# DLRM tower kernel: start-up order of the on-chip table lookups, hand-off granularity between the first top layer and its ReLU, and placement of the upper layers at the end of the batch

A Trainium2 kernel in raw Bass, reviewed for correctness before it was run.

## The reference

~~~python
import numpy as np
import jax
import jax.numpy as jnp
def _softmax(x, axis=-1):
    return jax.nn.softmax(x, axis=axis)
def _gelu(x):
    return jax.nn.gelu(x, approximate=True)
def _silu(x):
    return jax.nn.silu(x)
def _sigmoid(x):
    return jax.nn.sigmoid(x)
def _layernorm(x, axis=-1, eps=1e-05):
    m = jnp.mean(x, axis=axis, keepdims=True)
    v = jnp.var(x, axis=axis, keepdims=True)
    return (x - m) / jnp.sqrt(v + eps)
def _scatter_add(tgt, idx, src, axis=0):
    return tgt.at[idx].add(src)
def _segment_sum(src, seg, n):
    return jax.ops.segment_sum(src, seg, n)
kernel_name = 'mk_dlrm_tower_d1_rec_r8_e22437'
def setup_inputs(seed: int=0):
    np.random.seed(seed)
    _w = jnp.asarray
    def _rec_inputs():
        import jax
        import jax.numpy as jnp
        _tk = jax.random.key(seed)
        ids = jnp.stack([jax.random.randint(jax.random.fold_in(_tk, 200 + f), (2048,), 0, v, jnp.int32) for f, v in enumerate([12500, 12500, 1250, 125000, 12500, 12500, 1250, 12500, 1000, 1000, 1000, 1000, 12500, 1250, 12500, 1000, 1000, 1000, 1000, 1000, 12500, 12500, 1250, 1000, 1000, 1000])], axis=1)
        tbl_0 = 0.05 * jax.random.normal(jax.random.fold_in(_tk, 500 + 0), (12500, 128), jnp.float32)
        tbl_1 = 0.05 * jax.random.normal(jax.random.fold_in(_tk, 500 + 1), (12500, 128), jnp.float32)
        tbl_2 = 0.05 * jax.random.normal(jax.random.fold_in(_tk, 500 + 2), (1250, 128), jnp.float32)
        tbl_3 = 0.05 * jax.random.normal(jax.random.fold_in(_tk, 500 + 3), (125000, 128), jnp.float32)
        tbl_4 = 0.05 * jax.random.normal(jax.random.fold_in(_tk, 500 + 4), (12500, 128), jnp.float32)
        tbl_5 = 0.05 * jax.random.normal(jax.random.fold_in(_tk, 500 + 5), (12500, 128), jnp.float32)
        tbl_6 = 0.05 * jax.random.normal(jax.random.fold_in(_tk, 500 + 6), (1250, 128), jnp.float32)
        tbl_7 = 0.05 * jax.random.normal(jax.random.fold_in(_tk, 500 + 7), (12500, 128), jnp.float32)
        tbl_8 = 0.05 * jax.random.normal(jax.random.fold_in(_tk, 500 + 8), (1000, 128), jnp.float32)
        tbl_9 = 0.05 * jax.random.normal(jax.random.fold_in(_tk, 500 + 9), (1000, 128), jnp.float32)
        tbl_10 = 0.05 * jax.random.normal(jax.random.fold_in(_tk, 500 + 10), (1000, 128), jnp.float32)
        tbl_11 = 0.05 * jax.random.normal(jax.random.fold_in(_tk, 500 + 11), (1000, 128), jnp.float32)
        tbl_12 = 0.05 * jax.random.normal(jax.random.fold_in(_tk, 500 + 12), (12500, 128), jnp.float32)
        tbl_13 = 0.05 * jax.random.normal(jax.random.fold_in(_tk, 500 + 13), (1250, 128), jnp.float32)
        tbl_14 = 0.05 * jax.random.normal(jax.random.fold_in(_tk, 500 + 14), (12500, 128), jnp.float32)
        tbl_15 = 0.05 * jax.random.normal(jax.random.fold_in(_tk, 500 + 15), (1000, 128), jnp.float32)
        tbl_16 = 0.05 * jax.random.normal(jax.random.fold_in(_tk, 500 + 16), (1000, 128), jnp.float32)
        tbl_17 = 0.05 * jax.random.normal(jax.random.fold_in(_tk, 500 + 17), (1000, 128), jnp.float32)
        tbl_18 = 0.05 * jax.random.normal(jax.random.fold_in(_tk, 500 + 18), (1000, 128), jnp.float32)
        tbl_19 = 0.05 * jax.random.normal(jax.random.fold_in(_tk, 500 + 19), (1000, 128), jnp.float32)
        tbl_20 = 0.05 * jax.random.normal(jax.random.fold_in(_tk, 500 + 20), (12500, 128), jnp.float32)
        tbl_21 = 0.05 * jax.random.normal(jax.random.fold_in(_tk, 500 + 21), (12500, 128), jnp.float32)
        tbl_22 = 0.05 * jax.random.normal(jax.random.fold_in(_tk, 500 + 22), (1250, 128), jnp.float32)
        tbl_23 = 0.05 * jax.random.normal(jax.random.fold_in(_tk, 500 + 23), (1000, 128), jnp.float32)
        tbl_24 = 0.05 * jax.random.normal(jax.random.fold_in(_tk, 500 + 24), (1000, 128), jnp.float32)
        tbl_25 = 0.05 * jax.random.normal(jax.random.fold_in(_tk, 500 + 25), (1000, 128), jnp.float32)
        _rk = jax.random.fold_in(_tk, 7)
        r_dense_features = -0.000520686 + 1.00062 * jax.random.normal(jax.random.fold_in(_rk, 101), (2048, 128), jnp.float32)
        W_top1 = 0.0405887 * jax.random.normal(jax.random.fold_in(_tk, 801), (607, 512), jnp.float32)
        W_top2 = 0.0441942 * jax.random.normal(jax.random.fold_in(_tk, 802), (512, 256), jnp.float32)
        W_top3 = 0.0625 * jax.random.normal(jax.random.fold_in(_tk, 803), (256, 1), jnp.float32)
        b_top1 = jnp.zeros((512,), jnp.float32)
        b_top2 = jnp.zeros((256,), jnp.float32)
        return (r_dense_features, ids, tbl_0, tbl_1, tbl_2, tbl_3, tbl_4, tbl_5, tbl_6, tbl_7, tbl_8, tbl_9, tbl_10, tbl_11, tbl_12, tbl_13, tbl_14, tbl_15, tbl_16, tbl_17, tbl_18, tbl_19, tbl_20, tbl_21, tbl_22, tbl_23, tbl_24, tbl_25, W_top1, b_top1, W_top2, b_top2, W_top3)
    r_dense_features, ids, tbl_0, tbl_1, tbl_2, tbl_3, tbl_4, tbl_5, tbl_6, tbl_7, tbl_8, tbl_9, tbl_10, tbl_11, tbl_12, tbl_13, tbl_14, tbl_15, tbl_16, tbl_17, tbl_18, tbl_19, tbl_20, tbl_21, tbl_22, tbl_23, tbl_24, tbl_25, W_top1, b_top1, W_top2, b_top2, W_top3 = _rec_inputs()
    def _L0_rec_setup():
        import jax, jax.numpy as jnp
        import numpy as np
        F = 26
        N = F + 1
        _TRIU_I, _TRIU_J = np.triu_indices(N, k=1)
        key = jax.random.key(seed)
        k1, k2 = jax.random.split(key)
        B, D = (2048, 128)
        dense_features = jax.random.normal(k1, (B, D), dtype=jnp.float32)
        sparse_features = jax.random.normal(k2, (B, F, D), dtype=jnp.float32)
        return {'dense_features': dense_features, 'sparse_features': sparse_features}
    _L0_rec_all = _L0_rec_setup()
    _L0_rec_in = {k: v for k, v in _L0_rec_all.items() if k in ()}
    del _L0_rec_all
    return {'r_dense_features': r_dense_features, 'ids': ids, 'tbl_0': tbl_0, 'tbl_1': tbl_1, 'tbl_2': tbl_2, 'tbl_3': tbl_3, 'tbl_4': tbl_4, 'tbl_5': tbl_5, 'tbl_6': tbl_6, 'tbl_7': tbl_7, 'tbl_8': tbl_8, 'tbl_9': tbl_9, 'tbl_10': tbl_10, 'tbl_11': tbl_11, 'tbl_12': tbl_12, 'tbl_13': tbl_13, 'tbl_14': tbl_14, 'tbl_15': tbl_15, 'tbl_16': tbl_16, 'tbl_17': tbl_17, 'tbl_18': tbl_18, 'tbl_19': tbl_19, 'tbl_20': tbl_20, 'tbl_21': tbl_21, 'tbl_22': tbl_22, 'tbl_23': tbl_23, 'tbl_24': tbl_24, 'tbl_25': tbl_25, 'W_top1': W_top1, 'b_top1': b_top1, 'W_top2': W_top2, 'b_top2': b_top2, 'W_top3': W_top3}
def reference(r_dense_features, ids, tbl_0, tbl_1, tbl_2, tbl_3, tbl_4, tbl_5, tbl_6, tbl_7, tbl_8, tbl_9, tbl_10, tbl_11, tbl_12, tbl_13, tbl_14, tbl_15, tbl_16, tbl_17, tbl_18, tbl_19, tbl_20, tbl_21, tbl_22, tbl_23, tbl_24, tbl_25, W_top1, b_top1, W_top2, b_top2, W_top3):
    import jax
    import jax.numpy as jnp
    def _L0_rec_ref(dense_features, sparse_features):
        import jax, jax.numpy as jnp
        import numpy as np
        F = 26
        N = F + 1
        _TRIU_I, _TRIU_J = np.triu_indices(N, k=1)
        combined = jnp.concatenate([dense_features[:, None, :], sparse_features], axis=1)
        interactions = jnp.einsum('bnd,bmd->bnm', combined, combined)
        interactions_flat = interactions[:, _TRIU_I, _TRIU_J]
        return jnp.concatenate([dense_features, interactions_flat], axis=1)
    e = jnp.stack([tbl_0[ids[:, 0]], tbl_1[ids[:, 1]], tbl_2[ids[:, 2]], tbl_3[ids[:, 3]], tbl_4[ids[:, 4]], tbl_5[ids[:, 5]], tbl_6[ids[:, 6]], tbl_7[ids[:, 7]], tbl_8[ids[:, 8]], tbl_9[ids[:, 9]], tbl_10[ids[:, 10]], tbl_11[ids[:, 11]], tbl_12[ids[:, 12]], tbl_13[ids[:, 13]], tbl_14[ids[:, 14]], tbl_15[ids[:, 15]], tbl_16[ids[:, 16]], tbl_17[ids[:, 17]], tbl_18[ids[:, 18]], tbl_19[ids[:, 19]], tbl_20[ids[:, 20]], tbl_21[ids[:, 21]], tbl_22[ids[:, 22]], tbl_23[ids[:, 23]], tbl_24[ids[:, 24]], tbl_25[ids[:, 25]]], axis=1)
    z = _L0_rec_ref(r_dense_features, e)
    z = z.reshape(z.shape[0], -1)
    h = jnp.concatenate([z, r_dense_features], axis=1)
    h = jnp.maximum(h @ W_top1 + b_top1, 0.0)
    h = jnp.maximum(h @ W_top2 + b_top2, 0.0)
    y = h @ W_top3
    return y
_drawn_inputs = setup_inputs
def setup_inputs(seed=0):
    import zlib
    import numpy as np
    out = dict(_drawn_inputs(seed))
    spreads = {'b_top1': (0.0, 0.1), 'b_top2': (0.0, 0.1)}
    factors = {}
    for name, (base, spread) in spreads.items():
        noise = np.random.default_rng([zlib.crc32(name.encode()), seed]).standard_normal(out[name].shape)
        drawn = base * np.exp(spread * noise) if base else spread * noise
        out[name] = jnp.asarray(drawn.astype(out[name].dtype))
    for name, factor in factors.items():
        out[name] = (out[name] * factor).astype(out[name].dtype)
    return out
~~~

## The kernel before

This version passed the check below.

~~~python
import numpy as np
import concourse.bass as bass
from concourse import mybir
from contextlib import ExitStack
P = 128
D = 128
TABLES = 26
FEATURES = TABLES + 1
SLOT = 28
LOOKED = [8, 9, 10, 11, 15, 16, 17, 18]
GATHERED = [k for k in range(TABLES) if k not in LOOKED]
LOOKS = len(LOOKED)
HALF = LOOKS // 2
STAGED = LOOKS - 2
PARTS = 8
GROUP_OF = 4
GROUPS = -(-len(GATHERED) // GROUP_OF)
STEPS = 2
AT_LAYER = [1, 2, 3]
IN_QUADRANT = P // STEPS // 4
SHIFTS = (FEATURES - 1) // 2
CHUNK_I = 9
CHUNKS = FEATURES // CHUNK_I
CHUNK_ROWS = CHUNK_I * SHIFTS
BANK = 512
H1 = 512
H2 = 256
L1 = H1 // P
L2 = H2 // P
def tables_of(group):
    return GATHERED[group * GROUP_OF:(group + 1) * GROUP_OF]
def runs_of(some_tables):
    runs = []
    for n, k in enumerate(some_tables):
        if runs and runs[-1][1] + runs[-1][2] == k:
            runs[-1][2] += 1
        else:
            runs.append([n, k, 1])
    return runs
def looks_after(m, u, group):
    looks = [(m + 1, r) for r in range(LOOKS // 2)] if u else [(m, r) for r in range(LOOKS // 2, LOOKS)]
    if isinstance(m, int) and m + u == 0:
        looks = [(0, r) for r in range(1, LOOKS)]
    return [look for n, look in enumerate(looks) if n * (GROUPS - 1) // len(looks) == group]
def build(nc, dense_t, ids, look_ids_rows, tables, w1_dense, w1_pairs, b1, w2, b2, w3, y):
    fp32, fp32r, int32 = mybir.dt.float32, mybir.dt.float32r, mybir.dt.int32
    ALU = mybir.AluOpType
    ACT = mybir.ActivationFunctionType
    batch = ids.shape[0]
    tiles = batch // P
    assert batch % (2 * P) == 0 and tiles >= 6
    look_rows = tables[LOOKED[0]].shape[0] // PARTS
    assert all(tables[k].shape[0] == look_rows * PARTS for k in LOOKED)
    assert look_rows <= P and look_rows * PARTS <= 4096 and 2 <= LOOKS <= 8 and LOOKS % 2 == 0
    assert FEATURES < 32 and batch <= FEATURES * P
    ctx = ExitStack()
    with ctx:
        def sbuf(name, shape, dt=fp32):
            return ctx.enter_context(nc.sbuf_tensor(name, shape, dt))
        def psum(name, shape):
            return ctx.enter_context(nc.psum_tensor(name, shape, fp32))
        def sem(name):
            return ctx.enter_context(nc.semaphore(name))
        rows = [sbuf(f"rows{u}", [P, len(GATHERED), D]) for u in range(2)]
        index = [sbuf(f"index{u}", [P, TABLES], int32) for u in range(2)]
        turned = sbuf("turned", [D, 2, P, SLOT])
        grams = [sbuf(f"grams{u}", [P, FEATURES, P]) for u in range(2)]
        pairs = [sbuf(f"pairs{u}", [P, CHUNKS, P]) for u in range(2)]
        hidden1 = sbuf("hidden1", [P, L1, P])
        hidden2 = sbuf("hidden2", [P, L2, P])
        y_row = grams[0][32:33].rearrange("p a b -> p (a b)")[:, 0:batch]
        dense_sb = sbuf("dense_sb", [D, batch])
        identity = sbuf("identity", [P, P])
        look_ids = sbuf("look_ids", [P, LOOKS, 2 * P], int32)
        row_number = sbuf("row_number", [P, PARTS], int32)
        table_high = sbuf("table_high", [P, LOOKS, PARTS, D], fp32r)
        table_low = sbuf("table_low", [P, LOOKS, PARTS, D], fp32r)
        looked_sb = sbuf("looked_sb", [D, STAGED, 2 * P])
        match = [sbuf(f"match{b}", [P, PARTS, 2 * P], fp32r) for b in range(2)]
        w1_dense_two = sbuf("w1_dense_two", [D, 2, H1])
        w1_dense_sum = w1_dense_two[:, 0, :]
        w1_pairs_sb = sbuf("w1_pairs_sb", [CHUNK_ROWS, CHUNKS, H1])
        w2_sb = sbuf("w2_sb", [P, L1, H2])
        w3_sb = sbuf("w3_sb", [P, L2])
        b1_sb = sbuf("b1_sb", [P, L1])
        b2_sb = sbuf("b2_sb", [P, L2])
        scratch = [nc.dram_tensor(f"scratch{u}", (FEATURES, FEATURES + SHIFTS, P), fp32).ap() for u in range(2)]
        def raw_table(n):
            place = turned[0:look_rows, 1] if n < 2 else grams[(n - 2) // 3][0:look_rows]
            at = (n if n < 2 else (n - 2) % 3) * PARTS * D
            return place.rearrange("p a b -> p (a b)")[:, at:at + PARTS * D]
        turn_ps = [psum(f"turn_ps{b}", [P, BANK]) for b in range(2)]
        gram_ps = [psum(f"gram_ps{b}", [P, BANK]) for b in range(2)]
        layer1_ps = psum("layer1_ps", [P, L1, P])
        layer23_ps = psum("layer23_ps", [P, BANK // P, P])
        layer2_ps = layer23_ps[:, 0:L2, :]
        layer3_ps = layer23_ps[0:1, L2, :]
        look_ps = psum("look_ps", [P, BANK])
        index_in = [sem(f"index_in{u}") for u in range(2)]
        look_ids_in = [sem(f"look_ids_in{h}") for h in range(2)]
        raw_table_in = [sem(f"raw_table_in{n}") for n in range(LOOKS)]
        dense_in = sem("dense_in")
        weights_in = sem("weights_in")
        gathered = [[sem(f"gathered{u}_{g}") for g in range(GROUPS)] for u in range(2)]
        tiles_opened = sem("tiles_opened")
        zeroed = sem("zeroed")
        identity_made = sem("identity_made")
        row_numbers_made = sem("row_numbers_made")
        tables_high = sem("tables_high")
        tables_split = sem("tables_split")
        weights_summed = sem("weights_summed")
        turn_done = [sem(f"turn_done{u}") for u in range(2)]
        turned_dve = sem("turned_dve")
        turned_act = sem("turned_act")
        match_ready = sem("match_ready")
        look_done = sem("look_done")
        looked = sem("looked")
        unpacked = sem("unpacked")
        gram_done = sem("gram_done")
        grams_dve = sem("grams_dve")
        grams_act = sem("grams_act")
        scratch_in = [sem(f"scratch_in{u}") for u in range(2)]
        pairs_in = [sem(f"pairs_in{u}") for u in range(2)]
        layer1_done = sem("layer1_done")
        hidden1_ready = sem("hidden1_ready")
        layer2_done = sem("layer2_done")
        hidden2_ready = sem("hidden2_ready")
        layer3_done = sem("layer3_done")
        y_copied = sem("y_copied")
        y_stored = sem("y_stored")
        WRITES, READS = 2 * 16, CHUNKS * 16
        def after(eng, sem, count):
            if not isinstance(count, int) or count > 0:
                eng.wait_ge(sem, count)
        def bank_of(u, group):
            return (GROUPS * u + group) % 2
        def groups_in_bank(bank, m, u, group):
            return GROUPS * m + (GROUPS * u + group + 1 - bank) // 2
        def next_look(m, r):
            return (m, r + 1) if r + 1 < LOOKS else (m + 1, 0)
        def has_next(m, r):
            return not (isinstance(m, int) and (m, r) == (tiles // 2 - 1, LOOKS - 1))
        block = ctx.enter_context(nc.Block())
        @block.sync
        def _(sp):
            def known(value):
                return value if isinstance(value, int) else sp.snap(sp.to_reg(value))
            def load_index(m, u):
                first = known((2 * m + u) * P)
                after(sp, turn_done[u], known(GROUPS * m))
                sp.dma_start(index[u][:], ids[bass.ds(first, P), :]).then_inc(index_in[u], 16)
            def load_look_ids(m, h):
                row, matched = (known(v) for v in (2 * m + h, LOOKS * (m - 1) + HALF * (h + 1)))
                after(sp, match_ready, matched)
                sp.dma_start(look_ids[:, HALF * h:HALF * (h + 1), :].rearrange("p n s -> p (n s)"),
                             look_ids_rows[bass.ds(row, 1)].broadcast_to([P, HALF * 2 * P])).then_inc(
                                 look_ids_in[h], 16)
            def repack(m, u):
                t = 2 * m + u
                copied, reads, writes, layer1s = (
                    known(v) for v in (STEPS * (t + 1), READS * m, WRITES * (m + 1), t - 1))
                sp.wait_ge(grams_dve, copied)
                sp.wait_ge(grams_act, copied)
                after(sp, pairs_in[u], reads)
                sp.dma_start(scratch[u][:, 0:FEATURES, :], grams[u][0:FEATURES]).then_inc(scratch_in[u], 16)
                sp.dma_start(scratch[u][:, FEATURES:, :],
                             grams[u][0:FEATURES, 0:SHIFTS, :]).then_inc(scratch_in[u], 16)
                sp.wait_ge(scratch_in[u], writes)
                after(sp, layer1_done, layer1s)
                width = FEATURES + SHIFTS
                for c in range(CHUNKS):
                    first = c * CHUNK_I * (width + 1) + 1
                    skewed = bass.AP(scratch[u].tensor, first * P, [[(width + 1) * P, CHUNK_I], [P, SHIFTS], [1, P]])
                    sp.dma_start(pairs[u][0:CHUNK_ROWS, c, :], skewed).then_inc(pairs_in[u], 16)
            load_index(0, 0)
            load_look_ids(0, 0)
            load_look_ids(0, 1)
            for n, k in enumerate(LOOKED):
                sp.dma_start(raw_table(n), tables[k].rearrange("(p c) d -> p (c d)", c=PARTS)).then_inc(
                    raw_table_in[n], 16)
            load_index(0, 1)
            sp.wait_ge(raw_table_in[LOOKS - 1], 16)
            sp.dma_start(dense_sb[:], dense_t).then_inc(dense_in, 16)
            sp.dma_start(w1_dense_two[:], w1_dense).then_inc(weights_in, 16)
            sp.dma_start(w1_pairs_sb[:], w1_pairs).then_inc(weights_in, 16)
            sp.dma_start(b1_sb[:], b1).then_inc(weights_in, 16)
            sp.dma_start(w2_sb[:], w2).then_inc(weights_in, 16)
            sp.dma_start(b2_sb[:], b2).then_inc(weights_in, 16)
            sp.dma_start(w3_sb[:], w3).then_inc(weights_in, 16)
            load_look_ids(1, 0)
            def step(m, u, more_ids=True):
                load_index(m, u)
                if more_ids:
                    load_look_ids(m + u, 1 - u)
                repack(m - 1, u)
            last_m = tiles // 2 - 1
            step(1, 0)
            step(1, 1)
            with sp.Fori(2, last_m) as m:
                step(m, 0)
                step(m, 1)
            step(last_m, 0)
            step(last_m, 1, more_ids=False)
            for u in range(2):
                repack(last_m, u)
            sp.wait_ge(y_copied, tiles + 1)
            sp.dma_start(y, y_row).then_inc(y_stored, 16)
            sp.wait_ge(y_stored, 16)
        @block.gpsimd
        def _(pool):
            def gather_tile(m, u):
                after(pool, turn_done[u], GROUPS * m)
                pool.wait_ge(index_in[u], 16 * (m + 1))
                pool.sem_inc(tiles_opened, 1)
                for group in range(GROUPS):
                    for n, k in enumerate(tables_of(group)):
                        pool.indirect_dma_start(
                            out=rows[u][:, group * GROUP_OF + n, :], out_offset=None, in_=tables[k],
                            in_offset=bass.IndirectOffsetOnAxis(ap=index[u][:, k:k + 1], axis=0),
                        ).then_inc(gathered[u][group], 16)
            nc.gpsimd.memset(identity[:], 0.0).then_inc(zeroed, 1)
            pool.wait_ge(zeroed, 1)
            nc.gpsimd.affine_select(out=identity[:], in_=identity[:], compare_op=ALU.not_equal, fill=1.0,
                                    base=0, pattern=[[-1, P]], channel_multiplier=1).then_inc(identity_made, 1)
            nc.gpsimd.iota(row_number[:], pattern=[[1, PARTS]], base=0,
                           channel_multiplier=PARTS).then_inc(row_numbers_made, 1)
            gather_tile(0, 0)
            gather_tile(0, 1)
            with pool.Fori(1, tiles // 2) as m:
                gather_tile(m, 0)
                gather_tile(m, 1)
        @block.tensor
        def _(pe):
            def turn(m, u, group):
                bank = bank_of(u, group)
                after(pe, (turned_dve, turned_act)[bank], groups_in_bank(bank, m, u, group))
                ks = tables_of(group)
                pe.wait_ge(gathered[u][group], 16 * len(ks) * (m + 1))
                for n in range(len(ks)):
                    last = nc.tensor.transpose(turn_ps[bank][:, n * P:(n + 1) * P],
                                               rows[u][:, group * GROUP_OF + n, :], identity[:])
                last.then_inc(turn_done[u], 1)
            def look(m, r):
                if isinstance(m, int) and m == 0:
                    pe.wait_ge(tables_split, r + 1)
                pe.wait_ge(match_ready, LOOKS * m + r + 1)
                after(pe, looked, LOOKS * m + r)
                for c in range(PARTS):
                    for part in (table_high, table_low):
                        last = nc.tensor.matmul(look_ps[:, 0:2 * P], part[0:look_rows, r, c, :],
                                                match[r % 2][0:look_rows, c, :],
                                                start=(c == 0 and part is table_high),
                                                stop=(c == PARTS - 1 and part is table_low))
                last.then_inc(look_done, 1)
            def gram(m, u, step):
                t = 2 * m + u
                if step == 0:
                    pe.wait_ge(turned_dve, groups_in_bank(0, m, u, GROUPS))
                    pe.wait_ge(turned_act, groups_in_bank(1, m, u, GROUPS))
                    pe.wait_ge(unpacked, m + 1)
                    pe.wait_ge(looked, LOOKS * (m + 1))
                after(pe, grams_dve, STEPS * t + step - 1)
                after(pe, grams_act, STEPS * t + step - 1)
                for s in range(4):
                    for x in range(IN_QUADRANT):
                        of_sample = turned[:, u, (step * 4 + s) * IN_QUADRANT + x, 0:FEATURES]
                        last = nc.tensor.matmul(
                            gram_ps[step][s * 32:s * 32 + FEATURES, x * FEATURES:(x + 1) * FEATURES],
                            of_sample, of_sample, start=True, stop=True)
                last.then_inc(gram_done, 1)
            def layer1(m, u):
                pe.wait_ge(pairs_in[u], READS * (m + 1))
                for o in range(L1):
                    nc.tensor.matmul(layer1_ps[:, o, :], w1_dense_sum[:, o * P:(o + 1) * P],
                                     dense_sb[:, bass.ts(2 * m + u, P)], start=True, stop=False)
                    for c in range(CHUNKS):
                        last = nc.tensor.matmul(layer1_ps[:, o, :], w1_pairs_sb[:, c, o * P:(o + 1) * P],
                                                pairs[u][0:CHUNK_ROWS, c, :],
                                                start=False, stop=(c == CHUNKS - 1))
                last.then_inc(layer1_done, 1)
            def layer2(m, u):
                t = 2 * m + u
                pe.wait_ge(hidden1_ready, t + 1)
                pe.wait_ge(y_copied, t + 1)
                for o in range(L2):
                    for c in range(L1):
                        last = nc.tensor.matmul(layer2_ps[:, o, :], w2_sb[:, c, o * P:(o + 1) * P],
                                                hidden1[:, c, :], start=(c == 0), stop=(c == L1 - 1))
                last.then_inc(layer2_done, 1)
            def layer3(m, u):
                pe.wait_ge(hidden2_ready, 2 * m + u + 1)
                for c in range(L2):
                    last = nc.tensor.matmul(layer3_ps, w3_sb[:, c:c + 1], hidden2[:, c, :],
                                            start=(c == 0), stop=(c == L2 - 1))
                last.then_inc(layer3_done, 1)
            def tile(m, u, grams=True, layers=True, looks=True):
                gm = m - 1 + u
                for group in range(GROUPS):
                    turn(m, u, group)
                    if looks:
                        for look_of in looks_after(m, u, group):
                            look(*look_of)
                    if grams and group < STEPS:
                        gram(gm, 1 - u, group)
                    if layers and group == AT_LAYER[0]:
                        layer1(m - 1, u)
                    if layers and group == AT_LAYER[1]:
                        layer2(m - 1, u)
                    if layers and group == AT_LAYER[2]:
                        layer3(m - 1, u)
            pe.wait_ge(identity_made, 1)
            look(0, 0)
            tile(0, 0, grams=False, layers=False)
            tile(0, 1, layers=False)
            pe.wait_ge(weights_summed, 1)
            pe.wait_ge(dense_in, 16)
            last_m = tiles // 2 - 1
            with pe.Fori(1, last_m) as m:
                tile(m, 0)
                tile(m, 1)
            tile(last_m, 0)
            tile(last_m, 1, looks=False)
            for step in range(STEPS):
                gram(last_m, 1, step)
            for u in range(2):
                layer1(last_m, u)
                layer2(last_m, u)
                layer3(last_m, u)
        def take_turned(eng, copy, done, m, u, group):
            eng.wait_ge(turn_done[u], GROUPS * m + group + 1)
            bank = turn_ps[bank_of(u, group)]
            for n, k, length in runs_of(tables_of(group)):
                last = copy(turned[:, u, :, 1 + k:1 + k + length],
                            bank[:, n * P:(n + length) * P].rearrange("d (f s) -> d s f", f=length))
            last.then_inc(done, 1)
        def take_gram(eng, copy, done, quadrants, m, u, step):
            eng.wait_ge(gram_done, STEPS * (2 * m + u) + step + 1)
            if step == 0:
                after(eng, scratch_in[u], WRITES * m)
            for s in quadrants:
                sample = (step * 4 + s) * IN_QUADRANT
                last = copy(grams[u][0:FEATURES, :, sample:sample + IN_QUADRANT],
                            gram_ps[step][s * 32:s * 32 + FEATURES, 0:IN_QUADRANT * FEATURES].rearrange(
                                "i (x j) -> i j x", j=FEATURES))
            last.then_inc(done, 1)
        @block.vector
        def _(dve):
            def matches(m, r):
                if r % HALF == 0:
                    dve.wait_ge(look_ids_in[r // HALF], 16 * (m + 1))
                after(dve, look_done, LOOKS * m + r - 1)
                shape = [look_rows, PARTS, 2 * P]
                nc.vector.tensor_tensor(
                    match[r % 2][0:look_rows], look_ids[0:look_rows, r].unsqueeze(1).broadcast_to(shape),
                    row_number[0:look_rows].unsqueeze(2).broadcast_to(shape),
                    ALU.is_equal).then_inc(match_ready, 1)
            def split_low(n):
                dve.wait_ge(tables_high, n + 1)
                nc.vector.tensor_tensor(table_low[0:look_rows, n].rearrange("p c d -> p (c d)"), raw_table(n),
                                        table_high[0:look_rows, n].bitcast(fp32).rearrange("p c d -> p (c d)"),
                                        ALU.subtract).then_inc(tables_split, 1)
            def relu2(m, u):
                dve.wait_ge(layer2_done, 2 * m + u + 1)
                for o in range(L2):
                    last = nc.vector.tensor_scalar(hidden2[:, o, :], layer2_ps[:, o, :], b2_sb[:, o:o + 1], 0.0,
                                                   ALU.add, ALU.max)
                last.then_inc(hidden2_ready, 1)
            def copy_y(m, u):
                t = 2 * m + u
                dve.wait_ge(layer3_done, t + 1)
                nc.vector.tensor_copy(y_row[:, bass.ts(t, P)], layer3_ps).then_inc(y_copied, 1)
            def take_steps(m, u, step):
                take_gram(dve, nc.vector.tensor_copy, grams_dve, (0, 1), m, u, step)
            def tile(m, u, grams=True, layers=True, looks=True):
                gm = m - 1 + u
                for group in range(GROUPS):
                    if bank_of(u, group) == 0:
                        take_turned(dve, nc.vector.tensor_copy, turned_dve, m, u, group)
                    if looks:
                        for look_of in looks_after(m, u, group):
                            if has_next(*look_of):
                                matches(*next_look(*look_of))
                    if grams and group < STEPS:
                        take_steps(gm, 1 - u, group)
                    if layers and group == AT_LAYER[1]:
                        relu2(m - 1, u)
                    if layers and group == AT_LAYER[2]:
                        copy_y(m - 1, u)
            dve.sem_inc(y_copied, 1)
            dve.wait_ge(row_numbers_made, 1)
            matches(0, 0)
            for n in range(LOOKS):
                split_low(n)
                if n == 2:
                    matches(0, 1)
            tile(0, 0, grams=False, layers=False)
            dve.wait_ge(weights_in, 6 * 16)
            nc.vector.tensor_tensor(w1_dense_sum, w1_dense_two[:, 0, :], w1_dense_two[:, 1, :],
                                    ALU.add).then_inc(weights_summed, 1)
            tile(0, 1, layers=False)
            last_m = tiles // 2 - 1
            with dve.Fori(1, last_m) as m:
                tile(m, 0)
                tile(m, 1)
            tile(last_m, 0)
            tile(last_m, 1, looks=False)
            for step in range(STEPS):
                take_steps(last_m, 1, step)
            for u in range(2):
                relu2(last_m, u)
                copy_y(last_m, u)
        @block.scalar
        def _(act):
            def relu1(m, u):
                act.wait_ge(layer1_done, 2 * m + u + 1)
                for o in range(L1):
                    last = nc.scalar.activation(hidden1[:, o, :], layer1_ps[:, o, :], ACT.Relu,
                                                bias=b1_sb[:, o:o + 1])
                last.then_inc(hidden1_ready, 1)
            def split_high(n):
                act.wait_ge(raw_table_in[n], 16)
                nc.scalar.copy(table_high[0:look_rows, n].rearrange("p c d -> p (c d)"),
                               raw_table(n)).then_inc(tables_high, 1)
            def take_look(m, r):
                if r == 0:
                    after(act, unpacked, m)
                act.wait_ge(look_done, LOOKS * m + r + 1)
                if r < STAGED:
                    nc.scalar.copy(looked_sb[:, r, :], look_ps[:, 0:2 * P]).then_inc(looked, 1)
                else:
                    nc.scalar.copy(turned[:, :, :, 1 + LOOKED[r]],
                                   look_ps[:, 0:2 * P].rearrange("d (u s) -> d u s", u=2)).then_inc(looked, 1)
            def unpack(m):
                act.wait_ge(looked, LOOKS * m + STAGED)
                for n in range(STAGED):
                    nc.scalar.copy(turned[:, :, :, 1 + LOOKED[n]],
                                   looked_sb[:, n, :].rearrange("d (u s) -> d u s", u=2))
                nc.scalar.copy(turned[:, :, :, 0],
                               dense_sb[:, bass.ts(m, 2 * P)].rearrange("d (u s) -> d u s", u=2)).then_inc(
                                   unpacked, 1)
            def take_steps(m, u, step):
                take_gram(act, nc.scalar.copy, grams_act, (2, 3), m, u, step)
            def tile(m, u, grams=True, layers=True, looks=True):
                gm = m - 1 + u
                for group in range(GROUPS):
                    if bank_of(u, group) == 1:
                        take_turned(act, nc.scalar.copy, turned_act, m, u, group)
                    if looks:
                        for look_of in looks_after(m, u, group):
                            take_look(*look_of)
                    if grams and group < STEPS:
                        take_steps(gm, 1 - u, group)
                    if layers and group == AT_LAYER[0]:
                        relu1(m - 1, u)
                    if u == 0 and group == (STEPS - 1 if grams else GROUPS - 3):
                        unpack(m)
            for n in range(LOOKS):
                split_high(n)
            take_look(0, 0)
            act.wait_ge(dense_in, 16)
            act.wait_ge(tables_split, 2)
            tile(0, 0, grams=False, layers=False)
            tile(0, 1, layers=False)
            act.wait_ge(weights_in, 6 * 16)
            last_m = tiles // 2 - 1
            with act.Fori(1, last_m) as m:
                tile(m, 0)
                tile(m, 1)
            tile(last_m, 0)
            tile(last_m, 1, looks=False)
            for step in range(STEPS):
                take_steps(last_m, 1, step)
            for u in range(2):
                relu1(last_m, u)
def kernel(**inputs):
    import concourse.bacc as bacc
    from concourse.bass_utils import run_bass_kernel_spmd
    a = {name: np.ascontiguousarray(value) for name, value in inputs.items()}
    w1, w2, w3 = a["W_top1"], a["W_top2"], a["W_top3"]
    batch = a["ids"].shape[0]
    n_pairs = FEATURES * (FEATURES - 1) // 2
    w1_dense = np.stack([w1[:D], w1[D + n_pairs:]], axis=1)
    row_of = {}
    for i in range(FEATURES):
        for j in range(i + 1, FEATURES):
            row_of[i, j] = D + len(row_of)
    order = [row_of[min(i, (i + s) % FEATURES), max(i, (i + s) % FEATURES)]
             for i in range(FEATURES) for s in range(1, SHIFTS + 1)]
    w1_pairs = w1[order].reshape(CHUNKS, CHUNK_ROWS, H1).transpose(1, 0, 2)
    look_ids_rows = a["ids"][:, LOOKED].reshape(batch // (2 * P), 2 * P, 2, HALF).transpose(0, 2, 3, 1)
    look_ids_rows = look_ids_rows.reshape(-1, HALF * 2 * P)
    arrays = {
        "dense_t": a["r_dense_features"].T, "ids": a["ids"], "look_ids_rows": look_ids_rows,
        **{f"table{k}": a[f"tbl_{k}"] for k in range(TABLES)},
        "w1_dense": w1_dense, "w1_pairs": w1_pairs, "b1": a["b_top1"].reshape(L1, P).T,
        "w2": w2.reshape(L1, P, H2).transpose(1, 0, 2), "b2": a["b_top2"].reshape(L2, P).T,
        "w3": w3.reshape(L2, P).T,
    }
    arrays = {name: np.ascontiguousarray(v) for name, v in arrays.items()}
    nc = bacc.Bacc("TRN2", target_bir_lowering=False, num_devices=1)
    ap = {name: nc.dram_tensor(f"in_{name}", v.shape, mybir.dt.from_np(v.dtype), kind="ExternalInput").ap()
          for name, v in arrays.items()}
    y = nc.dram_tensor("out_y", (1, batch), mybir.dt.float32, kind="ExternalOutput").ap()
    build(nc, ap["dense_t"], ap["ids"], ap["look_ids_rows"], [ap[f"table{k}"] for k in range(TABLES)],
          ap["w1_dense"], ap["w1_pairs"], ap["b1"], ap["w2"], ap["b2"], ap["w3"], y)
    result = run_bass_kernel_spmd(nc, [{f"in_{name}": v for name, v in arrays.items()}], core_ids=[0])
    return result.results[0]["out_y"].reshape(batch, 1)
~~~

## The change

The change shortens the start, steady state and tail of a hand-synchronised kernel. Two one-hot lookups (`EARLY = 2`) now run before the first tile, so TensorE works while the first gathers are still arriving. `layer1_done` now counts each of the four 128-column output blocks, so ScalarE can apply bias and ReLU to one block while TensorE computes the next. In the last tile, layers 2 and 3 of `(last_m - 1, 1)` move behind the final Gram matmuls, so those Grams and the repack that depends on them start sooner.

~~~diff
--- before.py
+++ after.py
@@ -10,8 +10,9 @@
 LOOKED = [8, 9, 10, 11, 15, 16, 17, 18]
 GATHERED = [k for k in range(TABLES) if k not in LOOKED]
 LOOKS = len(LOOKED)
 HALF = LOOKS // 2
+EARLY = 2
 STAGED = LOOKS - 2
 PARTS = 8
 GROUP_OF = 4
 GROUPS = -(-len(GATHERED) // GROUP_OF)
@@ -39,9 +40,9 @@
     return runs
 def looks_after(m, u, group):
     looks = [(m + 1, r) for r in range(LOOKS // 2)] if u else [(m, r) for r in range(LOOKS // 2, LOOKS)]
     if isinstance(m, int) and m + u == 0:
-        looks = [(0, r) for r in range(1, LOOKS)]
+        looks = [(0, r) for r in range(EARLY, LOOKS)]
     return [look for n, look in enumerate(looks) if n * (GROUPS - 1) // len(looks) == group]
 def build(nc, dense_t, ids, look_ids_rows, tables, w1_dense, w1_pairs, b1, w2, b2, w3, y):
     fp32, fp32r, int32 = mybir.dt.float32, mybir.dt.float32r, mybir.dt.int32
     ALU = mybir.AluOpType
@@ -157,9 +158,9 @@
                                  look_ids_in[h], 16)
             def repack(m, u):
                 t = 2 * m + u
                 copied, reads, writes, layer1s = (
-                    known(v) for v in (STEPS * (t + 1), READS * m, WRITES * (m + 1), t - 1))
+                    known(v) for v in (STEPS * (t + 1), READS * m, WRITES * (m + 1), L1 * (t - 1)))
                 sp.wait_ge(grams_dve, copied)
                 sp.wait_ge(grams_act, copied)
                 after(sp, pairs_in[u], reads)
                 sp.dma_start(scratch[u][:, 0:FEATURES, :], grams[u][0:FEATURES]).then_inc(scratch_in[u], 16)
@@ -276,9 +277,9 @@
                     for c in range(CHUNKS):
                         last = nc.tensor.matmul(layer1_ps[:, o, :], w1_pairs_sb[:, c, o * P:(o + 1) * P],
                                                 pairs[u][0:CHUNK_ROWS, c, :],
                                                 start=False, stop=(c == CHUNKS - 1))
-                last.then_inc(layer1_done, 1)
+                    last.then_inc(layer1_done, 1)
             def layer2(m, u):
                 t = 2 * m + u
                 pe.wait_ge(hidden1_ready, t + 1)
                 pe.wait_ge(y_copied, t + 1)
@@ -292,9 +293,9 @@
                 for c in range(L2):
                     last = nc.tensor.matmul(layer3_ps, w3_sb[:, c:c + 1], hidden2[:, c, :],
                                             start=(c == 0), stop=(c == L2 - 1))
                 last.then_inc(layer3_done, 1)
-            def tile(m, u, grams=True, layers=True, looks=True):
+            def tile(m, u, grams=True, layers=True, looks=True, last=False):
                 gm = m - 1 + u
                 for group in range(GROUPS):
                     turn(m, u, group)
                     if looks:
@@ -303,14 +304,15 @@
                     if grams and group < STEPS:
                         gram(gm, 1 - u, group)
                     if layers and group == AT_LAYER[0]:
                         layer1(m - 1, u)
-                    if layers and group == AT_LAYER[1]:
+                    if layers and group == AT_LAYER[1] and not last:
                         layer2(m - 1, u)
-                    if layers and group == AT_LAYER[2]:
+                    if layers and group == AT_LAYER[2] and not last:
                         layer3(m - 1, u)
             pe.wait_ge(identity_made, 1)
-            look(0, 0)
+            for r in range(EARLY):
+                look(0, r)
             tile(0, 0, grams=False, layers=False)
             tile(0, 1, layers=False)
             pe.wait_ge(weights_summed, 1)
             pe.wait_ge(dense_in, 16)
@@ -318,11 +320,13 @@
             with pe.Fori(1, last_m) as m:
                 tile(m, 0)
                 tile(m, 1)
             tile(last_m, 0)
-            tile(last_m, 1, looks=False)
+            tile(last_m, 1, looks=False, last=True)
             for step in range(STEPS):
                 gram(last_m, 1, step)
+            layer2(last_m - 1, 1)
+            layer3(last_m - 1, 1)
             for u in range(2):
                 layer1(last_m, u)
                 layer2(last_m, u)
                 layer3(last_m, u)
@@ -370,9 +374,9 @@
                 dve.wait_ge(layer3_done, t + 1)
                 nc.vector.tensor_copy(y_row[:, bass.ts(t, P)], layer3_ps).then_inc(y_copied, 1)
             def take_steps(m, u, step):
                 take_gram(dve, nc.vector.tensor_copy, grams_dve, (0, 1), m, u, step)
-            def tile(m, u, grams=True, layers=True, looks=True):
+            def tile(m, u, grams=True, layers=True, looks=True, last=False):
                 gm = m - 1 + u
                 for group in range(GROUPS):
                     if bank_of(u, group) == 0:
                         take_turned(dve, nc.vector.tensor_copy, turned_dve, m, u, group)
@@ -381,19 +385,19 @@
                             if has_next(*look_of):
                                 matches(*next_look(*look_of))
                     if grams and group < STEPS:
                         take_steps(gm, 1 - u, group)
-                    if layers and group == AT_LAYER[1]:
+                    if layers and group == AT_LAYER[1] and not last:
                         relu2(m - 1, u)
-                    if layers and group == AT_LAYER[2]:
+                    if layers and group == AT_LAYER[2] and not last:
                         copy_y(m - 1, u)
             dve.sem_inc(y_copied, 1)
             dve.wait_ge(row_numbers_made, 1)
             matches(0, 0)
             for n in range(LOOKS):
                 split_low(n)
-                if n == 2:
-                    matches(0, 1)
+                if n in (2, 5):
+                    matches(0, (n + 1) // 3)
             tile(0, 0, grams=False, layers=False)
             dve.wait_ge(weights_in, 6 * 16)
             nc.vector.tensor_tensor(w1_dense_sum, w1_dense_two[:, 0, :], w1_dense_two[:, 1, :],
                                     ALU.add).then_inc(weights_summed, 1)
@@ -402,19 +406,21 @@
             with dve.Fori(1, last_m) as m:
                 tile(m, 0)
                 tile(m, 1)
             tile(last_m, 0)
-            tile(last_m, 1, looks=False)
+            tile(last_m, 1, looks=False, last=True)
             for step in range(STEPS):
                 take_steps(last_m, 1, step)
+            relu2(last_m - 1, 1)
+            copy_y(last_m - 1, 1)
             for u in range(2):
                 relu2(last_m, u)
                 copy_y(last_m, u)
         @block.scalar
         def _(act):
             def relu1(m, u):
-                act.wait_ge(layer1_done, 2 * m + u + 1)
                 for o in range(L1):
+                    act.wait_ge(layer1_done, L1 * (2 * m + u) + o + 1)
                     last = nc.scalar.activation(hidden1[:, o, :], layer1_ps[:, o, :], ACT.Relu,
                                                 bias=b1_sb[:, o:o + 1])
                 last.then_inc(hidden1_ready, 1)
             def split_high(n):
@@ -439,9 +445,9 @@
                                dense_sb[:, bass.ts(m, 2 * P)].rearrange("d (u s) -> d u s", u=2)).then_inc(
                                    unpacked, 1)
             def take_steps(m, u, step):
                 take_gram(act, nc.scalar.copy, grams_act, (2, 3), m, u, step)
-            def tile(m, u, grams=True, layers=True, looks=True):
+            def tile(m, u, grams=True, layers=True, looks=True, last=False):
                 gm = m - 1 + u
                 for group in range(GROUPS):
                     if bank_of(u, group) == 1:
                         take_turned(act, nc.scalar.copy, turned_act, m, u, group)
@@ -455,9 +461,10 @@
                     if u == 0 and group == (STEPS - 1 if grams else GROUPS - 3):
                         unpack(m)
             for n in range(LOOKS):
                 split_high(n)
-            take_look(0, 0)
+            for r in range(EARLY):
+                take_look(0, r)
             act.wait_ge(dense_in, 16)
             act.wait_ge(tables_split, 2)
             tile(0, 0, grams=False, layers=False)
             tile(0, 1, layers=False)
@@ -466,9 +473,9 @@
             with act.Fori(1, last_m) as m:
                 tile(m, 0)
                 tile(m, 1)
             tile(last_m, 0)
-            tile(last_m, 1, looks=False)
+            tile(last_m, 1, looks=False, last=True)
             for step in range(STEPS):
                 take_steps(last_m, 1, step)
             for u in range(2):
                 relu1(last_m, u)
~~~

## The check

The check is the build for the chip, then a run in the instruction-level simulator with its race detector on. The run must end, and the outputs must be finite and agree with the reference within bounds. The ways it can end:

A. it passes
B. a data race: two accesses to the same memory (SBUF, PSUM or DRAM) that nothing orders, a PSUM bank conflict among them
C. a semaphore race: a wait that different increments can meet, or an increment or clear that is not ordered with a wait and can change what the wait sees
D. deadlock or hang: instructions wait on each other for ever, whether the build finds the cycle, the simulator stops, or the run times out
E. NaN or inf turns up in an output or on the way
F. wrong values: finite, but they differ from the reference by more than the check allows
G. a read of memory that was never written or still holds another tile's data, or an access out of bounds
H. the build refuses the kernel: no space, an operand or instruction that the hardware rules do not allow, or a check of the builder such as low-precision accumulation
I. the chip stops the program with an error

## The review, before the run

**Layer 1 PSUM (highest risk).** `layer1_ps = psum("layer1_ps", [P, L1, P])` is 4 × 128 × 4 bytes = 2048 bytes per partition. All four output blocks therefore share one bank, on all four quadrants.

Before the change, `last.then_inc(layer1_done, 1)` stood after the `o` loop. ScalarE touched the bank only when TensorE had finished it. Now the increment fires after each `o`, and `relu1` waits for `L1 * (2 * m + u) + o + 1`.

Take tile 0. After block 0, `layer1_done` = 1 and ScalarE starts `activation(hidden1[:, 0, :], layer1_ps[:, 0, :], ...)`. TensorE waits for nothing and issues the four matmuls of block 1 into `layer1_ps[:, 1, :]`. The bytes are disjoint, but the bank and quadrants are the same.

No semaphore runs from ScalarE back to TensorE between blocks. The first on `relu1`'s reads is `pe.wait_ge(hidden1_ready, t + 1)` in `layer2`, after all four blocks. The Trainium skill's PSUM page says a TensorE write and a ScalarE read of one bank and quadrant collide even at disjoint columns. The overlap first occurs at `layer1(0, 0)` in `tile(1, 0)`, the loop's first trip, and recurs on every tile.

The rest of the kernel avoids this. `take_gram` gives VectorE quadrants 0–1 and ScalarE quadrants 2–3. `layer2` waits on `y_copied` before writing beside `layer3_ps`. The earlier pass therefore does not show that such an overlap is tolerated.

**Layer 1 accumulation.** Each block's `start=True` comes after the previous block's group has closed. Clearing the bank's written bits loses no partial sum. Values would be right if the accesses were ordered.

**`layer1_done` counts.** There are four increments per tile and 64 over 16 tiles. `repack` waits for `L1 * (t - 1)`, all blocks of tile t-2, before overwriting `pairs[u]`. At t = 0 and t = 1 the values are -4 and 0, and `after` skips them. Safe.

**`hidden1` and `hidden2` reuse.** Block 0 of layer 1 for tile t follows layer 2 of t-1 in TensorE order, including in the reordered tail. ScalarE therefore cannot overwrite `hidden1` early. Layer 3 of t-1 likewise precedes layer 2 of t.

**Early looks.**
- VectorE makes `matches(0, 0)`, `(0, 1)` after n = 2 and `(0, 2)` after n = 5. The last reuses `match[0]` and waits for `look_done` ≥ 1.
- `look(0, 0)` needs only `tables_split` 1 and `match_ready` 1, so there is no cycle.
- `look(0, 1)` needs `looked` ≥ 1, which `take_look(0, 0)` gives. ScalarE finishes all eight `split_high` calls first.
- The remaining six looks fall in groups 0,0,1,2,2,3 on all three engines. VectorE produces 3,4 | 5 | 6,7 | (1,0), so none is skipped or repeated.
- `unpack(0)` at group 2 needs `looked` ≥ 6 and finds 7.

**Raw tables inside `turned` and `grams`.** ScalarE still waits for `tables_split` ≥ 2 before writing `turned`. `look(0, 7)` waits for 8 before any Gram result can overwrite `grams`. Safe.

**Tail.** TensorE and VectorE both skip layers 2 and 3 of `(last_m - 1, 1)` in the last tile, then run them after the final Gram steps. ScalarE keeps `relu1` at group 1. `y_copied` reaches t+1 from `copy_y(last_m - 1, 0)`. Layer 1 of `(last_m, 0)` still follows the `hidden1_ready` wait. The final `tiles + 1` is reached. No deadlock.

**Shapes, dtypes, uninitialised reads, numerics.** Operands and arithmetic are unchanged. The new register expressions have the same form as existing ones.

**Least trust:** the per-block `last.then_inc(layer1_done, 1)` together with the single-bank `layer1_ps`.

A 0.19, B 0.74, C 0.01, D 0.02, E 0.005, F 0.01, G 0.005, H 0.01, I 0.01

Forecast: B.

## The result

The version failed with a data race.

~~~text
PsumBankConflict: PSUM bank conflict (core 0): Activation READ(layer1_ps) and the earlier PE WRITE(layer1_ps) both use PSUM bank 4, partitions 0-31, and nothing orders them: the earlier instruction is PE instruction #538 and engine Activation is only synchronized with PE instructions through #528. Two engines may not access one 2048-byte PSUM bank within the same 32-partition quadrant at the same time, reads included and whether or not their bytes overlap (here partitions 0-127 on PE and 0-127 on Activation): the bank is one single-ported RAM per partition and the hardware does not arbitrate. On trn2 the NEFF runs to completion and NRT reports TRAINIUM_NC_ERROR_TYPE_PSUM_COLLISION (NRT_EXEC_COMPLETED_WITH_ERR, code 1004), a colliding read can return corrupted data and a colliding Activation or DVE write is mostly dropped; measured for every pairing of a PE write, an Activation read or write and a DVE read or write in one block, clean across quadrants and across banks. Order the two with a semaphore wait, or put them on different banks. (neuron-cc's scheduler fences such pairs, in a pass concourse does not run; Tile serializes the accesses to each PSUM bank.)
Prior Instruction I-1174 :  PE Matmult out=[dt.float32@layer1_ps_set+384:[[512, 128], [1, 128]]] in=[dt.float32@pairs0_set:[[384, 117], [1, 128]], dt.float32@w1_pairs_sb_set+384:[[1536, 117], [1, 128]]] start_tensor_calc=False stop_tensor_calc=False tile_size=(128, 128) tile_position=(0, 0) 
Current Instruction I-2585 : ACT Activation wait:S[layer1_done]>=R[Activation_tmp_2582] out=[dt.float32@hidden1_set:[[512, 128], [1, 128]]] in=[dt.float32@layer1_ps_set:[[512, 128], [1, 128]], dt.float32@b1_sb_set:[[4, 128], [1, 1]], 1, 0] func=ActivationFunctionType.Relu 
~~~

## The repair

A later version passed the same check. Against the failing version:

~~~diff
--- before.py
+++ after.py
@@ -92,7 +92,7 @@
             return place.rearrange("p a b -> p (a b)")[:, at:at + PARTS * D]
         turn_ps = [psum(f"turn_ps{b}", [P, BANK]) for b in range(2)]
         gram_ps = [psum(f"gram_ps{b}", [P, BANK]) for b in range(2)]
-        layer1_ps = psum("layer1_ps", [P, L1, P])
+        layer1_ps = [psum(f"layer1_ps{h}", [P, L1 // 2, P]) for h in range(2)]
         layer23_ps = psum("layer23_ps", [P, BANK // P, P])
         layer2_ps = layer23_ps[:, 0:L2, :]
         layer3_ps = layer23_ps[0:1, L2, :]
@@ -159,7 +159,7 @@
             def repack(m, u):
                 t = 2 * m + u
                 copied, reads, writes, layer1s = (
-                    known(v) for v in (STEPS * (t + 1), READS * m, WRITES * (m + 1), L1 * (t - 1)))
+                    known(v) for v in (STEPS * (t + 1), READS * m, WRITES * (m + 1), 2 * (t - 1)))
                 sp.wait_ge(grams_dve, copied)
                 sp.wait_ge(grams_act, copied)
                 after(sp, pairs_in[u], reads)
@@ -272,13 +272,14 @@
             def layer1(m, u):
                 pe.wait_ge(pairs_in[u], READS * (m + 1))
                 for o in range(L1):
-                    nc.tensor.matmul(layer1_ps[:, o, :], w1_dense_sum[:, o * P:(o + 1) * P],
+                    nc.tensor.matmul(layer1_ps[o // 2][:, o % 2, :], w1_dense_sum[:, o * P:(o + 1) * P],
                                      dense_sb[:, bass.ts(2 * m + u, P)], start=True, stop=False)
                     for c in range(CHUNKS):
-                        last = nc.tensor.matmul(layer1_ps[:, o, :], w1_pairs_sb[:, c, o * P:(o + 1) * P],
+                        last = nc.tensor.matmul(layer1_ps[o // 2][:, o % 2, :], w1_pairs_sb[:, c, o * P:(o + 1) * P],
                                                 pairs[u][0:CHUNK_ROWS, c, :],
                                                 start=False, stop=(c == CHUNKS - 1))
-                    last.then_inc(layer1_done, 1)
+                    if o % 2 == 1:
+                        last.then_inc(layer1_done, 1)
             def layer2(m, u):
                 t = 2 * m + u
                 pe.wait_ge(hidden1_ready, t + 1)
@@ -419,8 +420,9 @@
         def _(act):
             def relu1(m, u):
                 for o in range(L1):
-                    act.wait_ge(layer1_done, L1 * (2 * m + u) + o + 1)
-                    last = nc.scalar.activation(hidden1[:, o, :], layer1_ps[:, o, :], ACT.Relu,
+                    if o % 2 == 0:
+                        act.wait_ge(layer1_done, 2 * (2 * m + u) + o // 2 + 1)
+                    last = nc.scalar.activation(hidden1[:, o, :], layer1_ps[o // 2][:, o % 2, :], ACT.Relu,
                                                 bias=b1_sb[:, o:o + 1])
                 last.then_inc(hidden1_ready, 1)
             def split_high(n):
~~~

## Which parts matter

Each of these was run through the same check:

- only the part of the repair at lines 162 to 162 (from `known(v) for v in (STEPS * (t + 1), READS * m, WRITES * (m + 1), L1 * `) of the failing version: failed with a data race, as before
- only the part of the repair at lines 275 to 281 (from `nc.tensor.matmul(layer1_ps[:, o, :], w1_dense_sum[:, o * P:(o + 1) * P`) of the failing version: was refused by the build ("IndexError: too many indices for AP: access pattern is 2-dimensional, but 3 were indexed /   line 233, in build: @block.tensor /   line 322, in _: tile(m, 0)")
- only the part of the repair at lines 422 to 423 (from `act.wait_ge(layer1_done, L1 * (2 * m + u) + o + 1)`) of the failing version: was refused by the build ("IndexError: too many indices for AP: access pattern is 2-dimensional, but 3 were indexed /   line 418, in build: @block.scalar /   line 475, in _: tile(m, 0)")
- the repair without its part at lines 95 to 95 (from `layer1_ps = psum("layer1_ps", [P, L1, P])`) of the failing version: was refused by the build ("IndexError: too many indices for AP: access pattern is 2-dimensional, but 3 were indexed /   line 233, in build: @block.tensor /   line 322, in _: tile(m, 0)")
- the repair without its part at lines 162 to 162 (from `known(v) for v in (STEPS * (t + 1), READS * m, WRITES * (m + 1), L1 * `) of the failing version: deadlocked ("DeadlockException: Deadlock detected! / simulate(): machine quiescent with 11 timeline(s) still parked — deadlock: /   core 0 I-220: parked on SemWait { wait: SyncWait { sync_type: semaphore, id: 146, ant_name: Some("layer1_done"), wait_mode: sem_ge_reg, wait_value: None, wait_reg: Some("SP_SP_tmp_209_snap_211") }, receive_overhead_ns: 0 }")

## Why

**The fault.** `layer1_ps = psum("layer1_ps", [P, L1, P])` is 4 × 128 × 4 = 2048 bytes per partition, one whole bank on all partitions. After `turn_ps` (banks 0–1) and `gram_ps` (banks 2–3) it is bank 4, the bank in the message.

The change moved `last.then_inc(layer1_done, 1)` inside the `o` loop and let `relu1` wait for `L1 * (2 * m + u) + o + 1`. ScalarE may therefore read block 0 as soon as block 0 is complete. TensorE goes straight on to blocks 1 to 3 of the same bank and waits for nothing in between. Its next wait on ScalarE's reads is `pe.wait_ge(hidden1_ready, t + 1)` in `layer2`, after all four blocks.

**The message, counted.** Count only transposes and matmuls on TensorE, from 1.

- The two early looks give 32.
- `tile(0, 0)` gives 18 + 6 × 16 = 114.
- `tile(0, 1)` gives 18 + 4 × 16 + 128 = 210. The total is 356.
- In the loop's first trip, `tile(1, 0)`, groups 0 and 1 each give 4 + 16 + 64 = 84 before layer 1. The total is 524.

`layer1(0, 0)` is then #525 to #540. Block 0 ends at #528, exactly the point through which "engine Activation is only synchronized". #538 is block 3, chunk 0. That agrees with `layer1_ps_set+384`, `w1_pairs_sb_set+384` and `pairs0_set`. The ScalarE instruction reads `layer1_ps_set` without an offset, which is block 0. The bytes are disjoint, but the bank and quadrants are the same.

**The repair.** Three parts work together.

- `layer1_ps` becomes two tensors of two blocks each. Each is 1024 bytes; that they lie in different banks is inferred from the passing run, since a shared bank would leave the same overlap.
- `if o % 2 == 1:` raises `layer1_done` only when a half is finished.
- `relu1` waits once per half, for `2 * (2 * m + u) + o // 2 + 1`.

ScalarE now reads the first half while TensorE writes the second, on another bank. The next tile's first write still follows the `hidden1_ready` wait in `layer2`. This cures the overlap: the two engines are on different banks, and part of the intended overlap of the two engines remains.

The line in `repack` does not remove the race. Run alone, it failed "with a data race, as before". It must still match the new rate of two increments per tile, because leaving it out deadlocked.

By count, that deadlock falls at tile 3. In code order, SyncE's `repack(1, 1)` waits for `layer1_done` ≥ 4 × 2 = 8 before it issues the reads into `pairs[1]`. TensorE's `layer1(1, 1)` waits for those reads before its own increments. Tiles 0 to 2 supply only 6. SyncE waits for TensorE, and TensorE waits for SyncE. The message shows SyncE parked on `layer1_done` with a register value, as this call in the `Fori` would have; it names no tile.

The other partial runs were refused with "too many indices for AP". They show that declaration and indexing must change together, and nothing about the race.

**Unrelated lines.** `EARLY`, the extra `matches` and the moved layers 2 and 3 stay in the passing version.

**Not settled.** No run separates the two banks from the per-half increments. Two banks with both per-block increments and per-block waits should still collide, block 1 against the read of block 0 (not run). One increment per tile on the old single bank should also pass, as that form did before the change (not run with the other edits). Why the checker named block 3 rather than an earlier block is not shown.

## On a chip

Yes, whenever the two accesses overlap in time: the Trainium skill's PSUM page reports that a TensorE write and a ScalarE read of one bank and quadrant raise `PSUM_COLLISION`, even on disjoint columns, with status 1004 and mostly wrong data for the reader. Here that data would pass through `hidden1` into `y`. How often the accesses would really overlap on a chip in this kernel was not run.

## The review in hindsight

The review was right about the cause, the letter and the place. The step that decided it was computing the size of `layer1_ps`: "4 × 128 × 4 bytes = 2048 bytes per partition. All four output blocks therefore share one bank". It then asked which semaphore runs back from ScalarE to TensorE, and found none between blocks: the first on `relu1`'s reads is `hidden1_ready`, after the fourth block.

It also placed the first overlap at `layer1(0, 0)` in the loop's first trip. The instruction numbers #528 and #538 confirm this by count.

It illustrated the overlap with block 1, while the tool reported a write to block 3. Both belong to the same unordered stretch, so this is no flaw in the argument.

It separated the bank conflict from the accumulation bits, and correctly found that each group is closed before the next `start=True`. Its count of four increments per tile against `L1 * (t - 1)` was also right. The deadlock in the repair run without that line shows how closely the two must agree.

## What to carry to other kernels

When a change makes a PSUM hand-off finer, so that a reader starts on one part while TensorE writes the next, compute which bank and quadrants each part occupies; the Trainium skill's PSUM page makes those the unit to guard, so disjoint columns are not enough. Put the parts on different banks, signal only when TensorE has left the bank to be read, and check that TensorE waits for the reader before it writes that bank again. When the number of increments per trip changes, recompute every wait on that semaphore on every engine: one wait left at the old multiple deadlocked here.
